# A change to a kernel

A Trainium2 kernel in Tile for eight cores. Each change is traced through the code before it is run; then its result is given, and at the end why.

## The inputs

From the reference program:

~~~python
kernel_name = 'mk_adaln_d1_jaxref_r4_0a29e5'
_drawn_inputs = setup_float32
def setup_float32(seed: int=0):
    np.random.seed(seed)
    _w = jnp.asarray
    def _L0_attn_setup():
        import jax, jax.numpy as jnp
        import numpy as np
        B, C, L = (64, 128, 1024)
        key = jax.random.key(0)
        x = jax.random.normal(key, (B, C, L), dtype=jnp.float32)
        return {'x': x}
    _L0_attn_in = _L0_attn_setup()
    def _L0_ffn_setup():
        import jax, jax.numpy as jnp
        import numpy as np
        D_MODEL = 1024
        D_FF = 2752
        key = jax.random.key(0)
        k1, k2, k3, k4 = jax.random.split(key, 4)
        x = jax.random.normal(k1, (2, 512, D_MODEL), dtype=jnp.float32)
        W_gate = jax.random.normal(k2, (D_FF, D_MODEL), dtype=jnp.float32) * D_MODEL ** (-0.5)
        W_up = jax.random.normal(k3, (D_FF, D_MODEL), dtype=jnp.float32) * D_MODEL ** (-0.5)
        W_down = jax.random.normal(k4, (D_MODEL, D_FF), dtype=jnp.float32) * D_FF ** (-0.5)
        return {'x': x, 'W_gate': W_gate, 'W_up': W_up, 'W_down': W_down}
    _L0_ffn_in = _L0_ffn_setup()
    _L0_c = _w((lambda *s: np.random.randn(*s).astype(np.float32) * 0.05)(2, 1024))
    _L0_wmod = _w((lambda *s: np.random.randn(*s).astype(np.float32) * 0.05)(1024, 6 * 1024) * 1024 ** (-0.5))
    _d = {'L0_attn_x': _L0_attn_in['x'], 'L0_ffn_W_gate': _L0_ffn_in['W_gate'], 'L0_ffn_W_up': _L0_ffn_in['W_up'], 'L0_ffn_W_down': _L0_ffn_in['W_down'], 'L0_c': _L0_c, 'L0_wmod': _L0_wmod}
    _x0 = _d['L0_attn_x']
    _d['L0_attn_x'] = jax.random.normal(jax.random.fold_in(jax.random.key(0), 1), (2, 2048, 1024), dtype=_x0.dtype)
    del _x0
    return _d
def setup_float32(seed=0):
    import zlib
    import numpy as np
    out = dict(_drawn_inputs(seed))
    spreads = {}
    factors = {}
    for name, (base, spread) in spreads.items():
        noise = np.random.default_rng([zlib.crc32(name.encode()), seed]).standard_normal(out[name].shape)
        drawn = base * np.exp(spread * noise) if base else spread * noise
        out[name] = jnp.asarray(drawn.astype(out[name].dtype))
    for name, factor in factors.items():
        out[name] = (out[name] * factor).astype(out[name].dtype)
    return out
def setup_inputs():
    return {k: jnp.asarray(v).astype(jnp.bfloat16) for k, v in setup_float32(0).items()}
~~~

## The kernel

This version passes the check below.

~~~python
import numpy as np
import concourse.bass as bass
import concourse.tile as tile
from concourse import mybir
from concourse.masks import make_identity
ALL = ("core_a", "core_b", "hbm")
BF = mybir.dt.bfloat16
F32 = mybir.dt.float32
ACTF = mybir.ActivationFunctionType
ALU = mybir.AluOpType
GROUPS = [list(range(8))]
NB = 8
NJ = 21
LEFT = 64
CHUNKS = [[0, 1, 2, 3, 4], [5, 6, 7, 8, 9], [10, 11, 12, 13, 14], [15, 16, 17, 18, 19, 20, 21]]
WDCH = [list(range(0, 11)), list(range(11, 22))]
def input_shard_spec():
    return {
        "L0_attn_x": (None, ALL, None),
        "L0_ffn_W_gate": (None, ALL),
        "L0_ffn_W_up": (None, ALL),
        "L0_ffn_W_down": (ALL, None),
    }
def kernel(tc, ins, outs):
    nc = tc.nc
    x_d = ins["L0_attn_x"]
    wg_d = ins["L0_ffn_W_gate"]
    wu_d = ins["L0_ffn_W_up"]
    wd_d = ins["L0_ffn_W_down"]
    c_d = ins["L0_c"]
    wm_d = ins["L0_wmod"]
    out = outs[0]
    sel_d = nc.inline_tensor(np.tile(np.eye(4, dtype=np.float32), (8, 1)), name="sel_tab")
    hl_d = nc.inline_tensor(np.kron(np.eye(8), np.tile(np.eye(2), (2, 1))).astype(np.float32), name="hl_tab")
    big = tc.tile_pool(name="big", bufs=1)
    per = tc.tile_pool(name="per", bufs=1)
    wrk = tc.tile_pool(name="wrk", bufs=3)
    with big as big, per as per, wrk as wrk, tc.tile_pool(name="drp", bufs=1, space=bass.MemoryType.DRAM) as drp:
        A0 = 0
        B0 = 45056
        C0 = B0 + 47104
        D0 = C0 + 22528
        E0 = D0 + 8704
        def tl(pool, shape, dt, name, **k):
            return pool.tile(shape, dt, name=name, **k)
        ch_cols = [sum(256 if j < NJ else 128 for j in ch) for ch in CHUNKS]
        ch_off = [A0, A0 + 20480, B0, B0 + 20480]
        V, SC, GP, PE = nc.vector, nc.scalar, nc.gpsimd, nc.tensor
        SC.preload_act_table_set("natural_log_exp_and_others")
        c_sb = tl(per, [16, 128], BF, "c_sb")
        SC.dma_start(c_sb[:], c_d[:, :].rearrange("b (k p) -> (b k) p", p=128))
        sel = tl(per, [32, 4], F32, "sel")
        hl = tl(per, [32, 16], F32, "hl")
        SC.dma_start(sel[:], sel_d[:, :])
        SC.dma_start(hl[:], hl_d[:, :])
        pid = nc.sync.partition_id()
        xs = tl(big, [128, 4, 1024], BF, "xs", offset=B0)
        for i in (0, 2, 1, 3):
            nc.sync.dma_start(xs[:, i, :], x_d[i // 2, (i % 2) * 128:(i % 2 + 1) * 128, :])
        wm = [tl(big, [128, 8, 384], BF, f"wm{h}", offset=B0 + 8192 + 6144 * h) for h in range(2)]
        def load_wm(h):
            for u in range(2):
                nc.sync.dma_start(
                    wm[h][:, 4 * u:4 * u + 4, :],
                    wm_d[512 * u:512 * (u + 1), bass.ds(pid * 384 + 3072 * h, 384)].rearrange("(k p) c -> p k c", p=128))
        NE = 10
        wgu_e = [tl(big, [128, NE * 128], BF, f"w_e{u}", offset=D0 + 2560 * u) for u in range(2)]
        LT = (NJ - NE) * 128 + 128
        wgu_l = [tl(big, [128, LT], BF, f"w_l{u}", offset=B0 + 20480 + 3072 * u) for u in range(2)]
        wd_sb = tl(big, [128, 2752], BF, "wd_sb", offset=B0 + 36864)
        def load_early(j0, j1):
            for w_sb, w_d in zip(wgu_e, (wg_d, wu_d)):
                v = w_d[0:NJ * 128, :].rearrange("(p j) d -> p j d", j=NJ)
                nc.sync.dma_start(w_sb[:, j0 * 128:j1 * 128].rearrange("p (j d) -> p j d", d=128), v[:, j0:j1, :])
        def load_late():
            for w_sb, w_d in zip(wgu_l, (wg_d, wu_d)):
                v = w_d[0:NJ * 128, :].rearrange("(p j) d -> p j d", j=NJ)
                nc.sync.dma_start(w_sb[:, 0:(NJ - NE) * 128].rearrange("p (j d) -> p j d", d=128), v[:, NE:NJ, :])
                nc.sync.dma_start(w_sb[0:LEFT, (NJ - NE) * 128:], w_d[NJ * 128:2752, :])
            nc.sync.dma_start(wd_sb[:], wd_d[:, :])
        load_wm(0)
        load_early(0, 5)
        load_wm(1)
        load_early(5, NE)
        ident = tl(per, [128, 128], BF, "ident")
        make_identity(nc, ident[:])
        oh = tl(per, [128, 32], BF, "oh")
        V.memset(oh[:], 0.0)
        V.memset(oh[:, 0:1], 1.0)
        ones = tl(per, [128, 128], BF, "ones")
        V.memset(ones[:], 1.0 / 1024.0)
        epst = tl(per, [128, 1], F32, "epst")
        V.memset(epst[:], 1e-5)
        stage = [tl(per, [128, ch_cols[i]], BF, f"stage{i}") for i in range(4)]
        stage_d = [tl(per, [128, 11, 128], BF, f"stage_d{i}") for i in range(2)]
        V.memset(stage_d[1][:, 10, :], 0.0)
        x1T = tl(per, [128, NB, 512], BF, "x1T")
        h2 = tl(per, [128, NB, 512], BF, "h2")
        strow = tl(big, [128, 1536], F32, "strow", offset=B0 + 36864)
        GP.memset(strow[64:128, 1024:1536], 0.0)
        K1 = tl(per, [128, 3, 8], F32, "K1")
        K2 = tl(per, [128, 3, 8], F32, "K2")
        K3 = tl(per, [128, 3, 8], F32, "K3")
        K4 = tl(per, [128, 3, 8], F32, "K4")
        GP.memset(K2[:, 2, :], 0.0)
        GP.memset(K3[:, 0, :], 0.0)
        def w_block(u, j):
            if j < NE:
                return wgu_e[u][:, j * 128:(j + 1) * 128]
            if j < NJ:
                return wgu_l[u][:, (j - NE) * 128:(j - NE + 1) * 128]
            return wgu_l[u][0:LEFT, (NJ - NE) * 128:]
        def transpose_chunk(i, alloc, evacs):
            blocks = []
            off = 0
            for j in CHUNKS[i]:
                for u in range(2):
                    n = 128 if j < NJ else LEFT
                    blocks.append((off, n, w_block(u, j), ident[0:n, 0:n]))
                    off += n
            n = 0
            while blocks:
                grp, blocks = blocks[:6], blocks[6:]
                pt = alloc([128, 1024], BF, "ptw")
                o0 = grp[0][0]
                for (o, m, src, idn) in grp:
                    PE.transpose(pt[:, o - o0:o - o0 + m], src, idn)
                e = grp[-1][0] + grp[-1][1]
                evacs[n % len(evacs)](stage[i][:, o0:e], pt[:, 0:e - o0])
                n += 1
        def transpose_wd(i, alloc, evacs):
            js = WDCH[i]
            for n, g in enumerate(range(0, 11, 6)):
                grp = js[g:g + 6]
                pt = alloc([128, 8, 128], BF, "ptd")
                for k, j in enumerate(grp):
                    if j < NJ:
                        src = wd_sb[:, 0:NJ * 128].rearrange("p (q j) -> p j q", j=NJ)[:, j, :]
                        PE.transpose(pt[:, k, :], src, ident[:])
                    else:
                        PE.transpose(pt[0:LEFT, k, :], wd_sb[:, NJ * 128:2752], ident[:])
                full = [j for j in grp if j < NJ]
                evacs[n % len(evacs)](stage_d[i][:, g:g + len(full), :], pt[:, 0:len(full), :])
                if len(full) < len(grp):
                    evacs[n % len(evacs)](stage_d[i][0:LEFT, g + len(full), :], pt[0:LEFT, len(full), :])
        wgu = [None] * 4
        def send_chunk(i):
            wgu[i] = tl(big, [128, 8, ch_cols[i]], BF, f"wgu{i}", offset=ch_off[i])
            with tc.collective(replica_groups=GROUPS, shared_outs=[wgu[i][:]], sems=1, stream=f"w{i % 2}") as cc:
                inc = cc.remote_dma_broadcast_einops(wgu[i][:], stage[i][:], remote_sem=cc.sems[0], repeat="R p f -> S p R f")
                cc.wait_inc(cc.sems[0], inc, acquire=[wgu[i][:]])
        psA = tc.tile_pool(name="psA", bufs=1, space=bass.MemoryType.PSUM)
        ET = mybir.EngineType
        with psA as ps, tc.manual_schedule(engines={ET.PE, ET.DVE, ET.Activation}):
            def trt(shape, dt, name):
                return tl(ps, shape, dt, name, tag="tr", bufs=2)
            def rowt(name):
                return tl(ps, [128, 512], F32, name, tag="row", bufs=2)
            def xbt(name):
                return tl(ps, [128, 512], F32, name, tag="xb", bufs=4)
            z = tl(big, [128, 4, 1024], BF, "z", offset=B0 + 20480)
            mv = tl(per, [128, 4, 2], F32, "mv")
            rs = tl(per, [128, 4], F32, "rs")
            junk = tl(big, [128, 1024], BF, "junk", offset=C0 + 20480)
            nm = tl(per, [128, 2], F32, "nm")
            qaa = tl(big, [128, 2, 1024], BF, "qaa", offset=C0)
            qab = tl(big, [128, 2, 1024], BF, "qab", offset=C0 + 4096)
            qbb = tl(big, [128, 2, 1024], BF, "qbb", offset=C0 + 8192)
            st = [tl(per, [128, 2, 6], F32, f"st{i}") for i in range(4)]
            def bn(i, h):
                V.bn_stats(st[i][:, h, :], xs[:, i, 512 * h:512 * (h + 1)])
            def aggr(i):
                V.bn_aggr(mv[:, i, :], st[i][:].rearrange("p a b -> p (a b)"))
            def rstd(i, sc=1.0):
                SC.activation(rs[:, i:i + 1], mv[:, i, 1:2], ACTF.Ln, bias=epst[:], scale=sc)
                SC.activation(rs[:, i:i + 1], rs[:, i:i + 1], ACTF.Exp, scale=-0.5)
            def zap(i):
                V.tensor_scalar(z[:, i, :], xs[:, i, :], mv[:, i, 0:1], rs[:, i:i + 1], op0=ALU.subtract, op1=ALU.mult)
            sp = [xbt("sp0"), xbt("sp1"), xbt("sp2")]
            def tsum(g, t, src):
                for h in range(2):
                    dst = sp[h][32 * g:32 * g + 32, :] if g < 4 else sp[2][32 * h:32 * h + 32, :]
                    PE.matmul(dst, oh[:], src[:, t, 512 * h:512 * (h + 1)], start=(t == 0), stop=(t == 1),
                              tile_position=(0, 32 * (g if g < 4 else h)))
            cT = tl(per, [128, 16], F32, "cT")
            th = tl(per, [128, 16], F32, "th")
            scT = tl(per, [128, 2, 16], BF, "scT")
            ps_c = trt([128, 16], BF, "ps_c")
            PE.transpose(ps_c[:], c_sb[:], ident[0:16, 0:16])
            bn(0, 0)
            bn(0, 1)
            aggr(0)
            SC.activation(junk[:], xs[:, 2, :], ACTF.Copy, accum_out=nm[:, 0:1])
            rstd(0)
            SC.activation(th[:], ps_c[:], ACTF.Exp, scale=-1.0)
            bn(1, 0)
            V.tensor_scalar(nm[:, 1:2], nm[:, 0:1], -1.0 / 1024.0, None, op0=ALU.mult)
            V.tensor_scalar(mv[:, 2, 0:1], nm[:, 0:1], 1.0 / 1024.0, None, op0=ALU.mult)
            SC.activation(junk[:], xs[:, 2, :], ACTF.Square, bias=nm[:, 1:2], accum_out=mv[:, 2, 1:2])
            bn(1, 1)
            aggr(1)
            V.tensor_copy(cT[:], ps_c[:])
            GP.tensor_scalar(th[:], th[:], 1.0, None, op0=ALU.add)
            zap(0)
            V.reciprocal(th[:], th[:])
            GP.tensor_tensor(th[:], th[:], cT[:], op=ALU.mult)
            GP.tensor_copy(scT[:, 0, :], th[:])
            GP.tensor_tensor(scT[:, 1, :], th[:], scT[:, 0, :], op=ALU.subtract)
            rstd(2, 1.0 / 1024.0)
            rstd(1)
            bn(3, 0)
            zap(2)
            GP.tensor_tensor(qbb[:, 0, :], z[:, 2, :], z[:, 2, :], op=ALU.mult)
            bn(3, 1)
            aggr(3)
            zap(1)
            SC.activation(qaa[:, 0, :], z[:, 0, :], ACTF.Square)
            rstd(3)
            SC.activation(qaa[:, 1, :], z[:, 1, :], ACTF.Square)
            V.tensor_tensor(qab[:, 0, :], z[:, 0, :], z[:, 2, :], op=ALU.mult)
            zap(3)
            V.tensor_tensor(qab[:, 1, :], z[:, 1, :], z[:, 3, :], op=ALU.mult)
            SA, CA, GA = range(3)
            scv = scT[:].rearrange("p u (b k) -> p (u b) k", k=8)
            def mod_rows(h):
                pm = rowt(f"pm{h}")
                for k in range(8):
                    PE.matmul(pm[0:4, 0:384], scv[:, :, k], wm[h][:, k, :], start=(k == 0), stop=(k == 7))
                row = tl(per, [4, 384], F32, f"modrow{h}")
                SC.copy(row[:], pm[0:4, 0:384])
                G = tl(per, [32, 384], F32, f"modG{h}")
                with tc.collective(replica_groups=GROUPS, shared_outs=[G[:]], sems=1, stream=f"mod{h}") as cc:
                    inc = cc.remote_dma_broadcast_einops(G[:], row[:], remote_sem=cc.sems[0], repeat="R b f -> S (R b) f")
                    cc.wait_inc(cc.sems[0], inc, acquire=[G[:]])
                return G
            def mod_cols(h, G):
                pc = trt([128, 3, 16], F32, f"pc{h}")
                for j in range(3):
                    PE.matmul(pc[:, j, :], G[:, j * 128:(j + 1) * 128], hl[:], start=True, stop=True)
                m = tl(per, [128, 2, 3, 8], F32, f"mod{h}")
                for b in range(2):
                    V.tensor_copy(
                        m[:, b].rearrange("p c k -> p (c k)").rearrange("p (r j) -> p r j", j=3),
                        pc[:].rearrange("p j (r b) -> p b r j", b=2)[:, b])
                return m
            za, zb = z[:, 0:2, :], z[:, 2:4, :]
            warm = trt([128, 512], F32, "warm")
            for _ in range(24):
                PE.matmul(warm[:, 0:128], ident[:], ident[:], start=True, stop=True)
            tsum(3, 0, za)
            tsum(2, 0, zb)
            G0 = mod_rows(0)
            SC.activation(qbb[:, 1, :], z[:, 3, :], ACTF.Square)
            tsum(0, 0, qaa)
            tsum(3, 1, za)
            tsum(1, 0, qab)
            tsum(0, 1, qaa)
            tsum(2, 1, zb)
            tsum(1, 1, qab)
            tsum(4, 0, qbb)
            tsum(4, 1, qbb)
            V.tensor_copy(strow[:, 0:512], sp[0][:])
            SC.copy(strow[:, 512:1024], sp[1][:])
            V.tensor_copy(strow[0:64, 1024:1536], sp[2][0:64, :])
            stG = tl(big, [32, 1536], F32, "stG", offset=E0)
            with tc.collective(replica_groups=GROUPS, shared_outs=[stG[:]], sems=1, stream="stat") as cc:
                inc = cc.remote_dma_broadcast_einops(stG[:], strow[0:128:32, :], remote_sem=cc.sems[0], repeat="R q f -> S (R q) f")
                cc.wait_inc(cc.sems[0], inc, acquire=[stG[:]])
            transpose_chunk(0, trt, [SC.copy, V.tensor_copy])
            G1 = mod_rows(1)
            send_chunk(0)
            transpose_chunk(1, trt, [SC.copy, V.tensor_copy])
            send_chunk(1)
            def clamp(eng, dst, src, shape):
                m = tl(wrk, shape, F32, "cl_m", tag="cl_m")
                s = tl(wrk, shape, F32, "cl_s", tag="cl_s")
                eng.scalar_tensor_tensor(m[:], src, -1.0, src, op0=ALU.mult, op1=ALU.max)
                eng.tensor_scalar(m[:], m[:], 0.25, None, op0=ALU.max)
                eng.tensor_scalar(s[:], src, 0.0, 2.0, op0=ALU.is_ge, op1=ALU.mult)
                eng.scalar_tensor_tensor(dst, s[:], -1.0, m[:], op0=ALU.add, op1=ALU.mult)
            NP = 4
            base = tl(big, [128, NB - NP, 512], BF, "base", offset=C0 + 16384)
            dg = tl(big, [128, 2, NB, 128], BF, "dg", offset=B0 + 8192)
            xb = [None] * NB
            def base_x(k):
                xb[k] = xbt(f"xb{k}")
                for i in range(4):
                    PE.matmul(xb[k][:, i * 128:(i + 1) * 128], xs[:, i, k * 128:(k + 1) * 128], ident[:], start=(i == 0), stop=False,
                              skip_group_check=True)
            def base_g(k):
                for b in range(2):
                    PE.matmul(xb[k][:, 256 * b:256 * (b + 1)], dg[:, b, k, :], hT[:, k, 256 * b:256 * (b + 1)], start=False,
                              stop=(k >= NP), skip_group_check=True)
                if k >= NP:
                    SC.copy(base[:, k - NP, :], xb[k][:])
            xb[4], xb[5] = None, None
            for k in (6, 7):
                base_x(k)
            mod = mod_cols(0, G0)
            A1 = tl(per, [128, 2, 8], F32, "A1")
            V.tensor_scalar(A1[:], mod[:, :, CA, :], 1.0, None, op0=ALU.add)
            g1 = tl(per, [128, 2, 8], F32, "g1")
            gg = tl(per, [128, 2, 8], F32, "gg")
            clamp(V, g1[:], mod[:, :, GA, :], [128, 2, 8])
            V.tensor_scalar(gg[:], g1[:], 2.0, None, op0=ALU.mult)
            Aa, Ab, sa_, sb_ = A1[:, 0, :], A1[:, 1, :], mod[:, 0, SA, :], mod[:, 1, SA, :]
            GP.tensor_tensor(K1[:, 0, :], Aa, Aa, op=ALU.mult)
            GP.tensor_tensor(K1[:, 1, :], Aa, Ab, op=ALU.mult)
            GP.tensor_tensor(K1[:, 2, :], Ab, Ab, op=ALU.mult)
            GP.tensor_tensor(K2[:, 1, :], Aa, sb_, op=ALU.mult)
            GP.tensor_tensor(K3[:, 1, :], Ab, sa_, op=ALU.mult)
            hT = tl(big, [128, NB, 512], BF, "hT", offset=B0 + 28672)
            Dt = tl(big, [128, NB, 256], BF, "Dt", offset=C0 + 12288)
            def h_blocks(blk, on_act):
                pt = trt([128, 2, 512], BF, "ptz")
                for u in range(2):
                    for i in range(4):
                        PE.transpose(pt[:, u, i * 128:(i + 1) * 128], z[:, i, (blk + u) * 128:(blk + u + 1) * 128], ident[:])
                for u in range(2):
                    k = blk + u
                    for b in range(2):
                        hs = slice(256 * b, 256 * b + 256)
                        if on_act:
                            SC.activation(hT[:, k, hs], pt[:, u, hs], ACTF.Identity,
                                          bias=mod[:, b, SA, k:k + 1], scale=A1[:, b, k:k + 1])
                        else:
                            V.tensor_scalar(hT[:, k, hs], pt[:, u, hs], A1[:, b, k:k + 1], mod[:, b, SA, k:k + 1],
                                            op0=ALU.mult, op1=ALU.add)
            def dmake(k):
                V.tensor_tensor(Dt[:, k, :], hT[:, k, 256:512], hT[:, k, 0:256], op=ALU.subtract)
            def dgmake(eng, k):
                for b in range(2):
                    eng.tensor_scalar(dg[:, b, k, :], ident[:], gg[:, b, k:k + 1], None, op0=ALU.mult)
            V.scalar_tensor_tensor(K2[:, 0, :], Aa, 2.0, sa_, op0=ALU.mult, op1=ALU.mult)
            V.scalar_tensor_tensor(K3[:, 2, :], Ab, 2.0, sb_, op0=ALU.mult, op1=ALU.mult)
            V.scalar_tensor_tensor(K4[:, 0, :], sa_, 2048.0, sa_, op0=ALU.mult, op1=ALU.mult)
            V.scalar_tensor_tensor(K4[:, 1, :], sa_, 2048.0, sb_, op0=ALU.mult, op1=ALU.mult)
            V.scalar_tensor_tensor(K4[:, 2, :], sb_, 2048.0, sb_, op0=ALU.mult, op1=ALU.mult)
            h_blocks(0, False)
            h_blocks(6, True)
            for k in (0, 1, 2, 3):
                dgmake(GP, k)
            ps_q = rowt("ps_q")[:, 0:40].rearrange("p (q k) -> p q k", k=8)
            for blk in range(NB):
                PE.matmul(ps_q[:, 0:4, blk], stG[:, blk * 128:(blk + 1) * 128], sel[:], start=True, stop=True)
            for u in range(4):
                PE.matmul(ps_q[:, 4, u:8:4], stG[:, 1024 + u * 128:1024 + (u + 1) * 128], sel[:, 0:2], start=True, stop=True)
            for k in (0, 1):
                base_x(k)
            h_blocks(2, True)
            h_blocks(4, True)
            T = tl(per, [128, 4, 3, 8], F32, "T")
            S3 = tl(per, [128, 3, 8], F32, "S3")
            M = tl(per, [128, 2, 8], F32, "M")
            E = tl(per, [128, 2, 2, 8], F32, "E")
            kap = tl(per, [128, 2, 8], F32, "kap")
            QAA, QAB, ZA_, ZB_, QBB = 0, 1, 3, 2, 4
            for p, q in enumerate((QAA, QAB, QBB)):
                V.tensor_tensor(T[:, 0, p, :], ps_q[:, q, :], K1[:, p, :], op=ALU.mult)
            for t, (q, K) in enumerate(((ZA_, K2), (ZB_, K3))):
                V.tensor_tensor(T[:, 1 + t], K[:], ps_q[:, q:q + 1, :].to_broadcast([128, 3, 8]), op=ALU.mult)
            V.tensor_tensor(T[:, 0], T[:, 0], K4[:], op=ALU.add)
            V.tensor_tensor(T[:, 1], T[:, 1], T[:, 2], op=ALU.add)
            dmake(0)
            V.tensor_tensor(S3[:], T[:, 0], T[:, 1], op=ALU.add)
            dmake(1)
            V.tensor_tensor(M[:], S3[:, 0:2, :], S3[:, 1:3, :], op=ALU.max)
            dgmake(V, 6)
            V.tensor_tensor(E[:, 0], S3[:, 0:2, :], M[:], op=ALU.subtract)
            V.tensor_tensor(E[:, 1], S3[:, 1:3, :], M[:], op=ALU.subtract)
            SC.activation(E[:], E[:], ACTF.Exp, scale=float(2048.0 ** -0.5))
            dgmake(V, 7)
            V.tensor_tensor(M[:], E[:, 0], E[:, 1], op=ALU.add)
            V.reciprocal(M[:], M[:])
            V.tensor_tensor(M[:], M[:], g1[:], op=ALU.mult)
            dgmake(V, 4)
            V.tensor_tensor(kap[:, 0, :], E[:, 1, 0, :], M[:, 0, :], op=ALU.mult)
            V.scalar_tensor_tensor(kap[:, 1, :], E[:, 0, 1, :], -1.0, M[:, 1, :], op0=ALU.mult, op1=ALU.mult)
            for k in (6, 7, 0, 1):
                base_g(k)
            for k in (2, 3):
                base_x(k)
                base_g(k)
            dk = tl(big, [128, 2, NP, 128], BF, "dk", offset=C0)
            def kapmm(k):
                for b in range(2):
                    V.tensor_scalar(dk[:, b, k, :], ident[:], kap[:, b, k:k + 1], None, op0=ALU.mult)
                    PE.matmul(xb[k][:, 256 * b:256 * (b + 1)], dk[:, b, k, :], Dt[:, k, :], start=False, stop=True,
                              skip_group_check=True)
                SC.copy(x1T[:, k, :], xb[k][:])
            def stt(k):
                for b in range(2):
                    V.scalar_tensor_tensor(x1T[:, k, 256 * b:256 * (b + 1)], Dt[:, k, :], kap[:, b, k:k + 1],
                                           base[:, k - NP, 256 * b:256 * (b + 1)] if k >= 6 else xb[k][:, 256 * b:256 * (b + 1)],
                                           op0=ALU.mult, op1=ALU.add)
            sqs = {k: tl(big, [128, 512], BF, f"sq{k}", offset=C0 + 4096 + 1024 * k) for k in range(8)}
            def square(eng, k):
                if eng is SC:
                    SC.activation(sqs[k][:], x1T[:, k, :], ACTF.Square)
                else:
                    eng.tensor_tensor(sqs[k][:], x1T[:, k, :], x1T[:, k, :], op=ALU.mult)
            def base_tr(k):
                xb[k] = trt([128, 512], F32, f"xb{k}")
                for i in range(4):
                    PE.matmul(xb[k][:, i * 128:(i + 1) * 128], xs[:, i, k * 128:(k + 1) * 128], ident[:], start=(i == 0), stop=False,
                              skip_group_check=True)
                for b in range(2):
                    PE.matmul(xb[k][:, 256 * b:256 * (b + 1)], dg[:, b, k, :], hT[:, k, 256 * b:256 * (b + 1)], start=False,
                              stop=True, skip_group_check=True)
            ps_m = rowt("ps_m")
            ps_v = rowt("ps_v")
            sumn = [0, 0]
            def sums(w, k):
                PE.matmul((ps_m, ps_v)[w][:], ones[:], (x1T[:, k, :], sqs[k][:])[w], start=(sumn[w] == 0), stop=(sumn[w] == NB - 1))
                sumn[w] += 1
            kapmm(0)
            square(GP, 0)
            kapmm(1)
            square(GP, 1)
            dmake(6)
            stt(6)
            dgmake(V, 5)
            base_tr(4)
            base_tr(5)
            dmake(7)
            stt(7)
            dmake(2)
            kapmm(2)
            square(SC, 6)
            dmake(3)
            kapmm(3)
            square(SC, 7)
            dmake(4)
            stt(4)
            square(V, 2)
            dmake(5)
            stt(5)
            square(SC, 4)
            square(V, 3)
            square(V, 5)
            for w, k in ((0, 0), (0, 1), (0, 6), (1, 0), (0, 7), (1, 6), (0, 2), (1, 1), (0, 3), (1, 7), (0, 4), (1, 2), (0, 5),
                         (1, 4), (1, 3), (1, 5)):
                sums(w, k)
            load_late()
            mean = tl(big, [128, 512], BF, "mean", offset=C0 + 20480)
            msq = tl(big, [128, 512], F32, "msq", offset=C0)
            rst = tl(big, [128, 512], BF, "rst", offset=C0 + 21504)
            hf = [slice(0, 256), slice(256, 512)]
            for b in range(2):
                SC.activation(msq[:, hf[b]], ps_m[:, hf[b]], ACTF.Square)
            for b in range(2):
                V.tensor_copy(mean[:, hf[b]], ps_m[:, hf[b]])
                V.tensor_tensor(msq[:, hf[b]], ps_v[:, hf[b]], msq[:, hf[b]], op=ALU.subtract)
            for b in range(2):
                SC.activation(msq[:, hf[b]], msq[:, hf[b]], ACTF.Ln, bias=epst[:])
                SC.activation(rst[:, hf[b]], msq[:, hf[b]], ACTF.Exp, scale=-0.5)
            mod2 = mod_cols(1, G1)
            SB, CB, GB = range(3)
            A2 = tl(per, [128, 2, 8], F32, "A2")
            V.tensor_scalar(A2[:], mod2[:, :, CB, :], 1.0, None, op0=ALU.add)
            def xm(k):
                V.tensor_tensor(h2[:, k, :], x1T[:, k, :], mean[:], op=ALU.subtract)
            for k in range(3):
                xm(k)
            for k in range(NB):
                V.tensor_tensor(h2[:, k, :], h2[:, k, :], rst[:], op=ALU.mult)
                V.tensor_scalar(h2[:, k, 0:256], h2[:, k, 0:256], A2[:, 0, k:k + 1], mod2[:, 0, SB, k:k + 1], op0=ALU.mult, op1=ALU.add)
                SC.activation(h2[:, k, 256:512], h2[:, k, 256:512], ACTF.Identity, bias=mod2[:, 1, SB, k:k + 1], scale=A2[:, 1, k:k + 1])
                if k + 3 < NB:
                    xm(k + 3)
        psB = tc.tile_pool(name="psB", bufs=1, space=bass.MemoryType.PSUM, reuse_waits="tile")
        with psB as ps:
            def trb(shape, dt, name):
                return tl(ps, shape, dt, name, tag="tr", bufs=2)
            actv = tl(big, [128, 22, 512], BF, "actv", offset=C0)
            def wcol(j):
                for i, ch in enumerate(CHUNKS):
                    if j in ch:
                        return wgu[i], (j - ch[0]) * 256
            first = 3
            groups = [list(range(first))] + [[j] for j in range(first, NJ)]
            for grp in groups:
                pg = {}
                for j in grp:
                    pg[j] = (tl(ps, [128, 512], F32, "pg", tag="mm", bufs=6), tl(ps, [128, 512], F32, "pu", tag="mm", bufs=6))
                for r in range(NB):
                    for j in grp:
                        wt, o = wcol(j)
                        PE.matmul(pg[j][0][:], wt[:, r, o:o + 128], h2[:, r, :], start=(r == 0), stop=(r == 7))
                        PE.matmul(pg[j][1][:], wt[:, r, o + 128:o + 256], h2[:, r, :], start=(r == 0), stop=(r == 7))
                for j in grp:
                    sg = tl(wrk, [128, 512], BF, "sg", tag="t512", bufs=5)
                    SC.activation(sg[:], pg[j][0][:], ACTF.Silu)
                    V.tensor_tensor(actv[:, j, :], pg[j][1][:], sg[:], op=ALU.mult)
                if grp[0] == 0:
                    for i in (2, 3):
                        transpose_chunk(i, trb, [V.tensor_copy])
                    for i in range(2):
                        transpose_wd(i, trb, [V.tensor_copy])
                    for i in (2, 3):
                        send_chunk(i)
            wt, o = wcol(21)
            pl = tl(ps, [128, 512], F32, "pl", tag="mm", bufs=6)
            for r in range(NB):
                PE.matmul(pl[:], wt[:, r, o:o + 128], h2[:, r, :], start=(r == 0), stop=(r == 7))
            sg = tl(wrk, [128, 512], BF, "sg", tag="t512", bufs=5)
            up = tl(wrk, [64, 512], BF, "up", tag="up", bufs=1)
            SC.activation(sg[0:64, :], pl[0:64, :], ACTF.Silu)
            SC.copy(up[:], pl[64:128, :])
            V.tensor_tensor(actv[0:64, 21, :], up[:], sg[0:64, :], op=ALU.mult)
            wd = [tl(big, [128, 8, 11, 128], BF, f"wd{i}", offset=A0 + 22528 * i) for i in range(2)]
            with tc.collective(replica_groups=GROUPS, shared_outs=[wd[0][:], wd[1][:]], sems=2, stream="w") as cc:
                incs = []
                for i in range(2):
                    incs.append(cc.remote_dma_broadcast_einops(
                        wd[i][:].rearrange("p r a b -> p r (a b)"), stage_d[i][:].rearrange("p a b -> p (a b)"),
                        remote_sem=cc.sems[i], repeat="R p f -> S p R f"))
                for i in range(2):
                    cc.wait_inc(cc.sems[i], incs[i], acquire=[wd[i][:]])
            x1k = tl(big, [128, 4, 1024], BF, "x1k", offset=D0)
            for t in range(4):
                pt = tl(ps, [128, 1024], BF, "ptx", tag="tr", bufs=2)
                for blk in range(NB):
                    nc.tensor.transpose(pt[:, blk * 128:(blk + 1) * 128], x1T[:, blk, t * 128:(t + 1) * 128], ident[:])
                nc.vector.tensor_copy(x1k[:, t, :], pt[:])
            gb = tl(big, [128, 2, 1024], F32, "gb", offset=E0)
            idf = tl(big, [128, 128], F32, "idf", offset=D0 + 8192)
            make_identity(nc, idf[:])
            g2 = tl(per, [128, 2, 8], F32, "g2")
            clamp(V, g2[:], mod2[:, :, GB, :], [128, 2, 8])
            pgt = tl(ps, [16, 128], F32, "pgt", tag="tr", bufs=2)
            nc.tensor.matmul(pgt[:], g2[:].rearrange("p b k -> p (b k)"), idf[:], start=True, stop=True)
            g2r = tl(per, [16, 128], F32, "g2r")
            nc.vector.tensor_copy(g2r[:], pgt[:])
            gbd = drp.tile([2, 1024], F32, name="gbd")
            nc.sync.dma_start(gbd[:].rearrange("b (k p) -> (b k) p", p=128), g2r[:])
            for b in range(2):
                nc.sync.dma_start(gb[:, b, :], gbd[b:b + 1, :].to_broadcast([128, 1024]))
            for t in range(4):
                b = t // 2
                ob = tl(wrk, [128, 1024], BF, "ob", tag="ob", bufs=2)
                for h in range(2):
                    po = tl(ps, [128, 512], F32, "po", tag="mm", bufs=6)
                    for j in range(22):
                        kk = 128 if j < NJ else LEFT
                        nc.tensor.matmul(po[:], actv[0:kk, j, t * 128:(t + 1) * 128],
                                         wd[j // 11][0:kk, 4 * h:4 * h + 4, j % 11, :], start=(j == 0), stop=(j == 21))
                    tmp = tl(wrk, [128, 512], BF, "tmp", tag="t512", bufs=5)
                    nc.vector.tensor_tensor(tmp[:], po[:], gb[:, b, 512 * h:512 * (h + 1)], op=ALU.mult)
                    nc.vector.tensor_tensor(ob[:, 512 * h:512 * (h + 1)], tmp[:], x1k[:, t, 512 * h:512 * (h + 1)], op=ALU.add)
                rec = tl(big, [128, 8, 1024], BF, f"rec{t}", offset=B0 + 16384 * (t % 2))
                with tc.collective(replica_groups=GROUPS, shared_outs=[rec[:]], sems=1, stream="o") as cc:
                    inc = cc.remote_dma_broadcast_einops(rec[:], ob[:], remote_sem=cc.sems[0], repeat="R p f -> S p R f")
                    cc.wait_inc(cc.sems[0], inc, acquire=[rec[:]])
                nc.sync.dma_start(
                    out[b].rearrange("(r t p) d -> t p r d", r=8, t=2)[t % 2], rec[:])
~~~

## The check

Each version is built for the chip and then run in the instruction-level simulator with its race detector on. The run must end, and the outputs must be finite and agree with the reference within bounds. A version can fail by a data race, a semaphore race, a deadlock, NaN or inf, wrong values, a read of memory that it has not written, or a refusal by the build. The simulator fills memory that was never written with NaN and refuses most reads of bytes that still belong to an earlier tile. Tile gives a tile its slot at its first write; tiles of one tag take their slots in the order in which the code first writes them, while other ready work may be reordered; a deadlock over slots is found when the kernel is built.

## Change 1, to the kernel above

~~~diff
--- before.py
+++ after.py
@@ -51,6 +51,7 @@
         SC.dma_start(c_sb[:], c_d[:, :].rearrange("b (k p) -> (b k) p", p=128))
         sel = tl(per, [32, 4], F32, "sel")
         hl = tl(per, [32, 16], F32, "hl")
+        selb = tl(per, [32, 4], BF, "selb")
         SC.dma_start(sel[:], sel_d[:, :])
         SC.dma_start(hl[:], hl_d[:, :])
         pid = nc.sync.partition_id()
@@ -67,7 +68,7 @@
         wgu_e = [tl(big, [128, NE * 128], BF, f"w_e{u}", offset=D0 + 2560 * u) for u in range(2)]
         LT = (NJ - NE) * 128 + 128
         wgu_l = [tl(big, [128, LT], BF, f"w_l{u}", offset=B0 + 20480 + 3072 * u) for u in range(2)]
-        wd_sb = tl(big, [128, 2752], BF, "wd_sb", offset=B0 + 36864)
+        wd_sb = tl(big, [128, 2752], BF, "wd_sb", offset=B0 + 28672)
         def load_early(j0, j1):
             for w_sb, w_d in zip(wgu_e, (wg_d, wu_d)):
                 v = w_d[0:NJ * 128, :].rearrange("(p j) d -> p j d", j=NJ)
@@ -96,8 +97,8 @@
         V.memset(stage_d[1][:, 10, :], 0.0)
         x1T = tl(per, [128, NB, 512], BF, "x1T")
         h2 = tl(per, [128, NB, 512], BF, "h2")
-        strow = tl(big, [128, 1536], F32, "strow", offset=B0 + 36864)
-        GP.memset(strow[64:128, 1024:1536], 0.0)
+        strow = tl(big, [128, 2, 1536], BF, "strow", offset=B0 + 36864)
+        GP.memset(strow[64:128, :, 1024:1536], 0.0)
         K1 = tl(per, [128, 3, 8], F32, "K1")
         K2 = tl(per, [128, 3, 8], F32, "K2")
         K3 = tl(per, [128, 3, 8], F32, "K3")
@@ -151,7 +152,9 @@
                 cc.wait_inc(cc.sems[0], inc, acquire=[wgu[i][:]])
         psA = tc.tile_pool(name="psA", bufs=1, space=bass.MemoryType.PSUM)
         ET = mybir.EngineType
-        with psA as ps, tc.manual_schedule(engines={ET.PE, ET.DVE, ET.Activation}):
+        sched = tc.manual_schedule(engines={ET.PE, ET.DVE, ET.Activation})
+        sched.__enter__()
+        with psA as ps:
             def trt(shape, dt, name):
                 return tl(ps, shape, dt, name, tag="tr", bufs=2)
             def rowt(name):
@@ -233,15 +236,15 @@
                     inc = cc.remote_dma_broadcast_einops(G[:], row[:], remote_sem=cc.sems[0], repeat="R b f -> S (R b) f")
                     cc.wait_inc(cc.sems[0], inc, acquire=[G[:]])
                 return G
-            def mod_cols(h, G):
-                pc = trt([128, 3, 16], F32, f"pc{h}")
+            def mod_cols(h, G, alloc):
+                pc = alloc(f"pc{h}")[:, 0:48].rearrange("p (j c) -> p j c", j=3)
                 for j in range(3):
                     PE.matmul(pc[:, j, :], G[:, j * 128:(j + 1) * 128], hl[:], start=True, stop=True)
                 m = tl(per, [128, 2, 3, 8], F32, f"mod{h}")
                 for b in range(2):
                     V.tensor_copy(
                         m[:, b].rearrange("p c k -> p (c k)").rearrange("p (r j) -> p r j", j=3),
-                        pc[:].rearrange("p j (r b) -> p b r j", b=2)[:, b])
+                        pc.rearrange("p j (r b) -> p b r j", b=2)[:, b])
                 return m
             za, zb = z[:, 0:2, :], z[:, 2:4, :]
             warm = trt([128, 512], F32, "warm")
@@ -250,7 +253,7 @@
             tsum(3, 0, za)
             tsum(2, 0, zb)
             G0 = mod_rows(0)
-            SC.activation(qbb[:, 1, :], z[:, 3, :], ACTF.Square)
+            V.tensor_tensor(qbb[:, 1, :], z[:, 3, :], z[:, 3, :], op=ALU.mult)
             tsum(0, 0, qaa)
             tsum(3, 1, za)
             tsum(1, 0, qab)
@@ -259,18 +262,18 @@
             tsum(1, 1, qab)
             tsum(4, 0, qbb)
             tsum(4, 1, qbb)
-            V.tensor_copy(strow[:, 0:512], sp[0][:])
-            SC.copy(strow[:, 512:1024], sp[1][:])
-            V.tensor_copy(strow[0:64, 1024:1536], sp[2][0:64, :])
-            stG = tl(big, [32, 1536], F32, "stG", offset=E0)
+            for i, p in enumerate((128, 128, 64)):
+                cs = slice(512 * i, 512 * i + 512)
+                SC.copy(strow[0:p, 0, cs], sp[i][0:p, :])
+                V.tensor_tensor(strow[0:p, 1, cs], sp[i][0:p, :], strow[0:p, 0, cs], op=ALU.subtract)
+            stG = tl(big, [32, 2, 1536], BF, "stG", offset=E0)
             with tc.collective(replica_groups=GROUPS, shared_outs=[stG[:]], sems=1, stream="stat") as cc:
-                inc = cc.remote_dma_broadcast_einops(stG[:], strow[0:128:32, :], remote_sem=cc.sems[0], repeat="R q f -> S (R q) f")
+                inc = cc.remote_dma_broadcast_einops(
+                    stG[:].rearrange("p u f -> p (u f)"), strow[0:128:32].rearrange("p u f -> p (u f)"),
+                    remote_sem=cc.sems[0], repeat="R q f -> S (R q) f")
                 cc.wait_inc(cc.sems[0], inc, acquire=[stG[:]])
             transpose_chunk(0, trt, [SC.copy, V.tensor_copy])
-            G1 = mod_rows(1)
             send_chunk(0)
-            transpose_chunk(1, trt, [SC.copy, V.tensor_copy])
-            send_chunk(1)
             def clamp(eng, dst, src, shape):
                 m = tl(wrk, shape, F32, "cl_m", tag="cl_m")
                 s = tl(wrk, shape, F32, "cl_s", tag="cl_s")
@@ -287,16 +290,16 @@
                 for i in range(4):
                     PE.matmul(xb[k][:, i * 128:(i + 1) * 128], xs[:, i, k * 128:(k + 1) * 128], ident[:], start=(i == 0), stop=False,
                               skip_group_check=True)
-            def base_g(k):
+            def base_g(k, copy=True):
                 for b in range(2):
                     PE.matmul(xb[k][:, 256 * b:256 * (b + 1)], dg[:, b, k, :], hT[:, k, 256 * b:256 * (b + 1)], start=False,
-                              stop=(k >= NP), skip_group_check=True)
-                if k >= NP:
+                              stop=(k >= 6), skip_group_check=True)
+                if k >= 6:
                     SC.copy(base[:, k - NP, :], xb[k][:])
-            xb[4], xb[5] = None, None
+            V.tensor_copy(selb[:], sel[:])
             for k in (6, 7):
                 base_x(k)
-            mod = mod_cols(0, G0)
+            mod = mod_cols(0, G0, rowt)
             A1 = tl(per, [128, 2, 8], F32, "A1")
             V.tensor_scalar(A1[:], mod[:, :, CA, :], 1.0, None, op0=ALU.add)
             g1 = tl(per, [128, 2, 8], F32, "g1")
@@ -311,7 +314,7 @@
             GP.tensor_tensor(K3[:, 1, :], Ab, sa_, op=ALU.mult)
             hT = tl(big, [128, NB, 512], BF, "hT", offset=B0 + 28672)
             Dt = tl(big, [128, NB, 256], BF, "Dt", offset=C0 + 12288)
-            def h_blocks(blk, on_act):
+            def h_blocks(blk, eng, mid=None):
                 pt = trt([128, 2, 512], BF, "ptz")
                 for u in range(2):
                     for i in range(4):
@@ -320,12 +323,14 @@
                     k = blk + u
                     for b in range(2):
                         hs = slice(256 * b, 256 * b + 256)
-                        if on_act:
+                        if eng is SC:
                             SC.activation(hT[:, k, hs], pt[:, u, hs], ACTF.Identity,
                                           bias=mod[:, b, SA, k:k + 1], scale=A1[:, b, k:k + 1])
                         else:
                             V.tensor_scalar(hT[:, k, hs], pt[:, u, hs], A1[:, b, k:k + 1], mod[:, b, SA, k:k + 1],
                                             op0=ALU.mult, op1=ALU.add)
+                    if u == 0 and mid is not None:
+                        mid()
             def dmake(k):
                 V.tensor_tensor(Dt[:, k, :], hT[:, k, 256:512], hT[:, k, 0:256], op=ALU.subtract)
             def dgmake(eng, k):
@@ -336,19 +341,22 @@
             V.scalar_tensor_tensor(K4[:, 0, :], sa_, 2048.0, sa_, op0=ALU.mult, op1=ALU.mult)
             V.scalar_tensor_tensor(K4[:, 1, :], sa_, 2048.0, sb_, op0=ALU.mult, op1=ALU.mult)
             V.scalar_tensor_tensor(K4[:, 2, :], sb_, 2048.0, sb_, op0=ALU.mult, op1=ALU.mult)
-            h_blocks(0, False)
-            h_blocks(6, True)
-            for k in (0, 1, 2, 3):
+            h_blocks(6, SC)
+            h_blocks(0, V)
+            G1 = mod_rows(1)
+            for k in (0, 1):
+                dgmake(GP, k)
+            for k in (6, 7):
+                GP.tensor_tensor(Dt[:, k, :], hT[:, k, 256:512], hT[:, k, 0:256], op=ALU.subtract)
+            for k in (2, 3):
                 dgmake(GP, k)
             ps_q = rowt("ps_q")[:, 0:40].rearrange("p (q k) -> p q k", k=8)
             for blk in range(NB):
-                PE.matmul(ps_q[:, 0:4, blk], stG[:, blk * 128:(blk + 1) * 128], sel[:], start=True, stop=True)
-            for u in range(4):
-                PE.matmul(ps_q[:, 4, u:8:4], stG[:, 1024 + u * 128:1024 + (u + 1) * 128], sel[:, 0:2], start=True, stop=True)
-            for k in (0, 1):
-                base_x(k)
-            h_blocks(2, True)
-            h_blocks(4, True)
+                for u in range(2):
+                    PE.matmul(ps_q[:, 0:4, blk], stG[:, u, blk * 128:(blk + 1) * 128], selb[:], start=(u == 0), stop=(u == 1))
+            for v in range(4):
+                for u in range(2):
+                    PE.matmul(ps_q[:, 4, v:8:4], stG[:, u, 1024 + v * 128:1024 + (v + 1) * 128], selb[:, 0:2], start=(u == 0), stop=(u == 1))
             T = tl(per, [128, 4, 3, 8], F32, "T")
             S3 = tl(per, [128, 3, 8], F32, "S3")
             M = tl(per, [128, 2, 8], F32, "M")
@@ -361,14 +369,20 @@
                 V.tensor_tensor(T[:, 1 + t], K[:], ps_q[:, q:q + 1, :].to_broadcast([128, 3, 8]), op=ALU.mult)
             V.tensor_tensor(T[:, 0], T[:, 0], K4[:], op=ALU.add)
             V.tensor_tensor(T[:, 1], T[:, 1], T[:, 2], op=ALU.add)
+            dgmake(V, 6)
+            V.tensor_tensor(S3[:], T[:, 0], T[:, 1], op=ALU.add)
             dmake(0)
-            V.tensor_tensor(S3[:], T[:, 0], T[:, 1], op=ALU.add)
+            V.tensor_tensor(M[:], S3[:, 0:2, :], S3[:, 1:3, :], op=ALU.max)
             dmake(1)
-            V.tensor_tensor(M[:], S3[:, 0:2, :], S3[:, 1:3, :], op=ALU.max)
-            dgmake(V, 6)
             V.tensor_tensor(E[:, 0], S3[:, 0:2, :], M[:], op=ALU.subtract)
             V.tensor_tensor(E[:, 1], S3[:, 1:3, :], M[:], op=ALU.subtract)
-            SC.activation(E[:], E[:], ACTF.Exp, scale=float(2048.0 ** -0.5))
+            h_blocks(2, SC, lambda: SC.activation(E[:], E[:], ACTF.Exp, scale=float(2048.0 ** -0.5)))
+            for k in (0, 1):
+                base_x(k)
+                base_g(k)
+            for k in (6, 7):
+                base_g(k)
+            h_blocks(4, SC)
             dgmake(V, 7)
             V.tensor_tensor(M[:], E[:, 0], E[:, 1], op=ALU.add)
             V.reciprocal(M[:], M[:])
@@ -376,12 +390,7 @@
             dgmake(V, 4)
             V.tensor_tensor(kap[:, 0, :], E[:, 1, 0, :], M[:, 0, :], op=ALU.mult)
             V.scalar_tensor_tensor(kap[:, 1, :], E[:, 0, 1, :], -1.0, M[:, 1, :], op0=ALU.mult, op1=ALU.mult)
-            for k in (6, 7, 0, 1):
-                base_g(k)
-            for k in (2, 3):
-                base_x(k)
-                base_g(k)
-            dk = tl(big, [128, 2, NP, 128], BF, "dk", offset=C0)
+            dk = tl(big, [128, 2, 6, 128], BF, "dk", offset=C0)
             def kapmm(k):
                 for b in range(2):
                     V.tensor_scalar(dk[:, b, k, :], ident[:], kap[:, b, k:k + 1], None, op0=ALU.mult)
@@ -391,8 +400,7 @@
             def stt(k):
                 for b in range(2):
                     V.scalar_tensor_tensor(x1T[:, k, 256 * b:256 * (b + 1)], Dt[:, k, :], kap[:, b, k:k + 1],
-                                           base[:, k - NP, 256 * b:256 * (b + 1)] if k >= 6 else xb[k][:, 256 * b:256 * (b + 1)],
-                                           op0=ALU.mult, op1=ALU.add)
+                                           base[:, k - NP, 256 * b:256 * (b + 1)], op0=ALU.mult, op1=ALU.add)
             sqs = {k: tl(big, [128, 512], BF, f"sq{k}", offset=C0 + 4096 + 1024 * k) for k in range(8)}
             def square(eng, k):
                 if eng is SC:
@@ -404,9 +412,6 @@
                 for i in range(4):
                     PE.matmul(xb[k][:, i * 128:(i + 1) * 128], xs[:, i, k * 128:(k + 1) * 128], ident[:], start=(i == 0), stop=False,
                               skip_group_check=True)
-                for b in range(2):
-                    PE.matmul(xb[k][:, 256 * b:256 * (b + 1)], dg[:, b, k, :], hT[:, k, 256 * b:256 * (b + 1)], start=False,
-                              stop=True, skip_group_check=True)
             ps_m = rowt("ps_m")
             ps_v = rowt("ps_v")
             sumn = [0, 0]
@@ -417,30 +422,33 @@
             square(GP, 0)
             kapmm(1)
             square(GP, 1)
-            dmake(6)
+            for k in (2, 3):
+                base_x(k)
+                base_g(k)
+            dmake(2)
+            kapmm(2)
+            dmake(3)
+            kapmm(3)
             stt(6)
             dgmake(V, 5)
-            base_tr(4)
-            base_tr(5)
-            dmake(7)
+            for k in (4, 5):
+                base_tr(k)
+                base_g(k, False)
+            dmake(4)
+            kapmm(4)
+            square(SC, 6)
+            dmake(5)
+            kapmm(5)
             stt(7)
-            dmake(2)
-            kapmm(2)
-            square(SC, 6)
-            dmake(3)
-            kapmm(3)
+            square(V, 2)
             square(SC, 7)
-            dmake(4)
-            stt(4)
-            square(V, 2)
-            dmake(5)
-            stt(5)
-            square(SC, 4)
             square(V, 3)
+            square(V, 4)
             square(V, 5)
-            for w, k in ((0, 0), (0, 1), (0, 6), (1, 0), (0, 7), (1, 6), (0, 2), (1, 1), (0, 3), (1, 7), (0, 4), (1, 2), (0, 5),
-                         (1, 4), (1, 3), (1, 5)):
+            for w, k in ((0, 0), (0, 1), (0, 2), (0, 3), (0, 6), (1, 0), (1, 6), (0, 4), (1, 2), (0, 5), (1, 1), (1, 3), (0, 7),
+                         (1, 4), (1, 7), (1, 5)):
                 sums(w, k)
+            mod2 = mod_cols(1, G1, lambda n: trt([128, 512], F32, n))
             load_late()
             mean = tl(big, [128, 512], BF, "mean", offset=C0 + 20480)
             msq = tl(big, [128, 512], F32, "msq", offset=C0)
@@ -449,12 +457,11 @@
             for b in range(2):
                 SC.activation(msq[:, hf[b]], ps_m[:, hf[b]], ACTF.Square)
             for b in range(2):
-                V.tensor_copy(mean[:, hf[b]], ps_m[:, hf[b]])
                 V.tensor_tensor(msq[:, hf[b]], ps_v[:, hf[b]], msq[:, hf[b]], op=ALU.subtract)
+            V.tensor_copy(mean[:], ps_m[:])
             for b in range(2):
                 SC.activation(msq[:, hf[b]], msq[:, hf[b]], ACTF.Ln, bias=epst[:])
                 SC.activation(rst[:, hf[b]], msq[:, hf[b]], ACTF.Exp, scale=-0.5)
-            mod2 = mod_cols(1, G1)
             SB, CB, GB = range(3)
             A2 = tl(per, [128, 2, 8], F32, "A2")
             V.tensor_scalar(A2[:], mod2[:, :, CB, :], 1.0, None, op0=ALU.add)
@@ -468,6 +475,9 @@
                 SC.activation(h2[:, k, 256:512], h2[:, k, 256:512], ACTF.Identity, bias=mod2[:, 1, SB, k:k + 1], scale=A2[:, 1, k:k + 1])
                 if k + 3 < NB:
                     xm(k + 3)
+                if k == 1:
+                    transpose_chunk(1, trt, [SC.copy])
+                    send_chunk(1)
         psB = tc.tile_pool(name="psB", bufs=1, space=bass.MemoryType.PSUM, reuse_waits="tile")
         with psB as ps:
             def trb(shape, dt, name):
@@ -508,6 +518,7 @@
             SC.activation(sg[0:64, :], pl[0:64, :], ACTF.Silu)
             SC.copy(up[:], pl[64:128, :])
             V.tensor_tensor(actv[0:64, 21, :], up[:], sg[0:64, :], op=ALU.mult)
+            sched.__exit__(None, None, None)
             wd = [tl(big, [128, 8, 11, 128], BF, f"wd{i}", offset=A0 + 22528 * i) for i in range(2)]
             with tc.collective(replica_groups=GROUPS, shared_outs=[wd[0][:], wd[1][:]], sems=2, stream="w") as cc:
                 incs = []
~~~

### Trace

1. Hunks in order.
 - `selb` [32,4] BF is new in `per`.
 - `wd_sb` moves from B0+36864 to B0+28672.
 - `strow` becomes [128,2,1536] BF, with its memset reshaped.
 - `manual_schedule` is entered by hand; its exit comes after the `actv` row 21.
 - `mod_cols` takes an `alloc`: `pc0` from tag `row`, `pc1` from tag `tr`.
 - The `qbb[:,1]` square goes to V.
 - `strow` is written as a high and a low BF part; `stG` is [32,2,1536] BF.
 - `mod_rows(1)` and chunk 1 move later.
 - `base_g` gets `copy` (unused in its body) and threshold 6; `selb` gets its copy.
 - `h_blocks` takes an engine and `mid`; order becomes 6, 0, then 2 and 4 later.
 - Dt 6 and 7 go to GP; `ps_q` sums two BF parts.
 - The E exp goes inside `h_blocks(2)`; `base_g` for 0, 1 and for 6, 7 moves ahead of `h_blocks(4)`, and `base_x` for 0, 1 moves behind `h_blocks(2)`.
 - `dk` grows to 6; k = 4, 5 use `kapmm`; `base_tr` loses its dg matmuls.
 - Sum order, `mod2` place, `mean` copy and the chunk 1 transposes change.

2. `wd_sb` at B0+28672 takes 2752*2 = 5504 bytes, to B0+34176. `hT` holds B0+28672 to B0+36864. Does a live `hT` meet the load? Its readers are `dmake`, the GP subtracts and `base_g`, all traced before `load_late()`. The load is the first write of `wd_sb`, so it takes the bytes after `hT` is released. `wgu_l` ends at B0+26624, below it. Clear.

3. `strow`: 2*1536*2 = 6144 bytes, the old 1536*4. The send reads rows 0, 32, 64, 96. Rows 64 and 96 have no `sp[2]` data; `GP.memset(strow[64:128, :, 1024:1536], 0.0)` covers both parts. The loop writes 128, 128 and 64 rows. `V.tensor_tensor(strow[0:p, 1, cs], sp[i][0:p, :], strow[0:p, 0, cs], ...)` has one PSUM input, which the Trainium skill's PSUM page permits for VectorE. `stG` is 6144 bytes as before.

4. `ps_q`: for blk 0, u=0 has start and u=1 has stop, into columns of one bank; blk 7 likewise. Does a later start spoil an earlier group? The skill's PSUM page says first_mm clears bits and not data, over the whole bank and the written quadrants. Each pair is finished before the next start, so no open sum is lost. `selb` is written by `V.tensor_copy(selb[:], sel[:])` ahead of these reads. Both operands are BF.

5. Tag `row`, two slots: pm0 s0, pc0 s1, pm1 s0, ps_q s1, ps_m s0, ps_v s1. pm0 is read by `SC.copy(row...)`, pc0 by the mod copies, pm1 by its row copy, ps_q by the T products, each before its reuse in code order. Tag `xb`, four slots: sp0 s0, sp1 s1, sp2 s2, xb6 s3, xb7 s0, xb0 s1, xb1 s2, xb2 s3, xb3 s0. xb2 needs the copy of xb6 into `base`, traced earlier with k >= 6. No cycle in these two tags.

6. Tag `tr`: ps_c, warm, two ptw, then ptz for 6, 0, 2, 4, then xb4, xb5, pc1, two ptw. xb4 waits for the reads of ptz of block 2, on SC; pc1 waits for `kapmm(4)`'s copy of xb4, traced earlier. This closes too.

7. `dg`: who writes each k before `base_g(k)` reads it? The writers in code order are:
 - `for k in (0, 1): dgmake(GP, k)`;
 - `for k in (2, 3): dgmake(GP, k)`;
 - `dgmake(V, 6)` after the `T[:, 1]` add;
 - `dgmake(V, 7)` and `dgmake(V, 4)`, after `h_blocks(4, SC)`;
 - `dgmake(V, 5)` after `stt(6)`.

 The readers are `base_g(0)` and `base_g(1)`, then `for k in (6, 7): base_g(k)`, then 2, 3, then 4, 5.
 For k=0, 1, 2, 3, 6, 4 and 5 the write is first. For k=7 the printed order is:

 `for k in (6, 7): base_g(k)`
 `h_blocks(4, SC)`
 `dgmake(V, 7)`

 So `base_g(7)` is traced before the only writer of `dg[:, b, 7, :]`.

8. Can the dependency still be found? Dependencies follow the access history at trace time. When `PE.matmul(xb[k]..., dg[:, b, k, :], hT[:, k, ...])` is traced with k=7, the history of `dg` holds k = 0, 1, 2, 3 and 6. No write of block 7 exists, so no wait for it can be made. The later `dgmake(V, 7)` becomes a write after that read, and waits for it. PE is in the manual schedule, so its order stays. In the old code `dgmake(V, 7)` followed the exp, ahead of `for k in (6, 7, 0, 1): base_g(k)`; moving the loop up broke that.

9. What lies in those bytes? `dg` starts at B0+8192; block 7 is at b*2048 + 7*256, so B0+9984 to B0+10240 and B0+12032 to B0+12288. `wm[0]` spans B0+8192 to B0+14336 and was loaded there. The bytes hold old `wm0` data and `dg` never wrote them, so the matmul reads another tile's data. The check refuses such a read; were they treated as unwritten they would be NaN. Either way the operand is not gg times the identity.

10. Does anything stop the build first? `dk` takes 2*6*128*2 = 3072 bytes from C0, below sq0 at C0+4096. Dt 6 and 7 on GP read `hT` after `h_blocks(6, SC)`. GP touches only SBUF. `hT` 2 and 3 are written before `base_g(2)`; Dt 4 and 5 before `kapmm(4)` and `kapmm(5)`; base slots 2 and 3 before `stt`.
 For a cycle at `base_g(7)`: PE waits for nothing on V there; SC's copy of xb7 waits for PE; V's `dgmake(7)` waits for PE. No loop forms. The E exp on SC waits for V's subtracts, which need `ps_q` and `hT` 0 and 1, all traced before.

11. The longer schedule over psB: group 0 takes six mm slots, each read by SC or V before j=3 reuses them. Transposes of chunks 2, 3 and wd are evacuated by V in order. `wgu3` at B0+20480 overlaps `wgu_l` and `wd_sb`, whose last reads are the transposes ahead of its send. No wait points forward. `mod2` and `sums` use only names defined earlier.

12. Weighing: one fault stands out and holds on every schedule, since the PE read of `dg` block 7 precedes its writer in code and the write waits for that read. The other moves were closed. The forecast is that the simulator refuses the read by `base_g(7)` of bytes that `dg` has not written, which still hold `wm0`'s data. NaN or wrong values would be the lesser alternatives.

Verdict before the run: it reads memory that it has not written, or goes out of bounds (chance of passing: 3 in 100).

### Result

The version read memory that it had not written, or went out of bounds.

~~~text
concourse.bass_interp.WorkerFailure: Worker process crashed during simulation: 1 (exit code 1), 2 (exit code 1), 3 (exit code 1), 4 (exit code 1), 5 (exit code 1), 6 (exit code 1), 7 (exit code 1), 8 (exit code 1)
Worker 1 raised RuntimeError: Attempt to read data for sbuf tensor dg_322 (id: 54) accessed memory that's potentially conflicting with
- wm0_120 (line 45, id: 11)
(The other workers' errors are in this exception's `raised`, and on stderr.)
~~~

## Trying a fix

Steps 7 to 9 found it: the message's read of `dg_322` (id 54) is `base_g(7)`, and `wm0_120` (line 45, id 11) still owns those bytes. The repair must write block 7 first; moving only its `dgmake` keeps the new PE order.

~~~diff
--- before.py
+++ after.py
@@ -377,4 +377,5 @@
             V.tensor_tensor(E[:, 0], S3[:, 0:2, :], M[:], op=ALU.subtract)
             V.tensor_tensor(E[:, 1], S3[:, 1:3, :], M[:], op=ALU.subtract)
+            dgmake(V, 7)
             h_blocks(2, SC, lambda: SC.activation(E[:], E[:], ACTF.Exp, scale=float(2048.0 ** -0.5)))
             for k in (0, 1):
@@ -384,5 +385,4 @@
                 base_g(k)
             h_blocks(4, SC)
-            dgmake(V, 7)
             V.tensor_tensor(M[:], E[:, 0], E[:, 1], op=ALU.add)
             V.reciprocal(M[:], M[:])
~~~

`dgmake(V, 7)` needs only `ident` and `gg`, both ready, so `base_g(7)` gains a wait on V that points backward and closes no cycle. No space or slot count changes. The other seven `dg` blocks are already written before their reads. The remaining risk is a second fault that the early crash hid, in the longer manual schedule or the moved collectives; the slot orders and offsets recounted show none. Chance of passing: 87 in 100.

The patched version passed the check.

The run confirms that block 7 of `dg` was the fault and that nothing behind it fails in the simulator; the patched version was not run on a chip. The patch cures the fault: the write now comes first in code order. It gives up no part of the change, and V's own instruction order is the same, since only SC and PE work stood between the two places. No other `dg` block needs mending.

## Why change 1 failed

The deciding rule, from the language and the code, is that Tile takes dependencies from the accesses in code order: in straight code like this, Tile by itself makes a read wait for a write of the same bytes only if that write is traced before it. In the kernel before the change, `dgmake(V, 7)` followed the `Exp` of `E` and preceded `for k in (6, 7, 0, 1): base_g(k)`. A chip would be harmed as well (not run): the engine would multiply by leftover weights instead of the scaled identity.

The trace in hindsight. The forecast was right. Steps 7 to 9 decided it, and they hold when recounted: the list of writers against readers, the missing wait, and the two byte ranges.

The patched version differs from the failing one only in where `dgmake(V, 7)` stands, and it passes. So the result also bears out, for the simulator, the conclusions of steps 2 to 6, 10 and 11 that no second fault stands there: the moved `wd_sb`, the two-part `strow`, the slots of tags `row`, `xb` and `tr`, and the order of the waits. It settles nothing about the chip.

To carry over. When a change moves a consuming loop earlier in a Tile kernel, or a writer of its operands later, list for every index of that loop the line that writes each operand, and check that this line still comes before the read in code order. An operand whose blocks are written one by one from scattered calls, as `dg` is, needs the check per block.
